# A change to a kernel

A Trainium2 kernel in raw Bass. Each change is traced through the code before it is run; then its result is given, and at the end why.

## The inputs

The reference program's inputs, by name, type and shape:

~~~text
x: float32 [3125, 128]
src: int32 [100000]
dst: int32 [100000]
edge_type_200: int32 [100000]
edge_weight1: float32 [100000, 1]
L0_gnn_V1: float32 [8, 128, 128]
L0_gnn_comp1: float32 [200, 8]
L0_gnn_loop1: float32 [128, 128]
L0_gnn_bias1: float32 [128]
L0_gnn_V2: float32 [8, 128, 128]
L0_gnn_comp2: float32 [200, 8]
L0_gnn_loop2: float32 [128, 128]
L0_gnn_bias2: float32 [128]
L1_gnn_W1: float32 [128, 128]
L1_gnn_b1: float32 [128]
L1_gnn_W2: float32 [128, 128]
L1_gnn_b2: float32 [128]
~~~

## The kernel

This version passes the check below. Parts that the changes do not touch are left out, as marked.

~~~python
from contextlib import ExitStack
import concourse.bass as bass
import numpy as np
from concourse import mybir
ALU = mybir.AluOpType
ACT = mybir.ActivationFunctionType
AX = mybir.AxisListType
F32, F16, BF16, I32, U8 = mybir.dt.float32, mybir.dt.float16, mybir.dt.bfloat16, mybir.dt.int32, mybir.dt.uint8
P = 128
N, D, E, R, NB = 3125, 128, 100000, 200, 8
GROUPS = -(-N // P)
LAST_ROWS = N - (GROUPS - 1) * P
TILES = 784
GATHERED = -(-E // P)
RAW = 7
XG = 5
QUAD = 4
QUADS = -(-GROUPS // QUAD)
PASS = 7
# ... lines 20 to 30 left out
CHUNK = 8
SLOTS_RING = 8
RING = SLOTS_RING * CHUNK
CHUNKS = TILES // CHUNK
CPG = 4
NODES = P // CPG
SRC_BLOCKS = GROUPS
# ... lines 38 to 47 left out
PE_ROW = CHUNK + 2
HALF_ROW = HALF + 1
PICK_HALVES = ((0, 13), (13, 12))
# ... lines 51 to 56 stand in the diff
TYPE_ROWS, TYPE_COLS = 125, E // 125
PAD_DST = 4000
EPS = 1e-5
def after(eng, sem, value):
    if isinstance(value, int) and value <= 0:
        return
    eng.wait_ge(sem, value)
def quad_slabs(q):
    return min(QUAD, GROUPS - q * QUAD) if isinstance(q, int) else QUAD
def is_group(g, number):
    return isinstance(g, int) and g == number
class Chain:
    def __init__(self, eng, sem, base=0):
        self.eng, self.sem, self.at, self.count = eng, sem, base, 0
    def link(self, ins):
        self.at, self.count = self.at + 1, self.count + 1
        ins.then_inc(self.sem, 1)
        self.eng.wait_ge(self.sem, self.at)
def semaphore(nc, t, ctx, name):
    if t.second_branch and t.numbers:
        return ctx.enter_context(nc.semaphore(name, num=t.numbers.pop()))
# ... lines 78 to 87 left out
def prepare(nc, io, t):
    x, src, dst, norm = io["x"], io["src"], io["dst"], io["edge_weight1"]
    with ExitStack() as ctx:
        sb = lambda n, s, d: ctx.enter_context(nc.sbuf_tensor("pre_" + n, s, d))
        sem = lambda n: ctx.enter_context(nc.semaphore("pre_" + n))
# ... lines 93 to 110 left out
        ps = lambda n: ctx.enter_context(nc.psum_tensor("pre_" + n, [P, 512], F32))
# ... lines 112 to 115 left out
        src_in, dst_in, norm_in = sem("src_in"), sem("dst_in"), sem("norm_in")
# ... lines 117 to 123 left out
        rows = (E - full) // P
# ... lines 125 to 127 left out
        def edge_loads(eng, raw, flat_dram, done):
            eng.dma_start(raw[:, 0:RAW - 1, :], flat_dram[0:full].rearrange("(c q e) -> q c e", q=P, e=P)).then_inc(done, 16)
            eng.dma_start(raw[0:rows, RAW - 1, :], flat_dram[full:full + rows * P].rearrange("(q e) -> q e", e=P)).then_inc(done, 16)
            eng.dma_start(raw[rows:rows + 1, RAW - 1, 0:tail], flat_dram[full + rows * P:E].rearrange("(q e) -> q e", q=1)).then_inc(done, 16)
        @block.sync
        def _(sp):
            for c in range(GROUPS // XG):
                g0, g1 = c * XG, min(c * XG + XG, GROUPS - 1)
                sp.dma_start(t.X[:, g0:g1, :], x[g0 * P:g1 * P, :].rearrange("(g p) d -> p g d", p=P)).then_inc(x_in[c], 16)
# ... lines 137 to 144 left out
            for l, name in enumerate(("L0_gnn_comp1", "L0_gnn_comp2")):
                for h in range(2):
                    sp.dma_start(comp[:, h, l * NB:(l + 1) * NB], io[name][h * RH:(h + 1) * RH, :]).then_inc(comp_in, 16)
            for i, name in enumerate(("L0_gnn_V1", "L0_gnn_V2")):
                sp.dma_start(t.V[i][:, :, :], io[name].rearrange("b d o -> d b o")).then_inc(w_in, 16)
            for i, name in enumerate(("L0_gnn_loop1", "L0_gnn_loop2", "L1_gnn_W1", "L1_gnn_W2")):
                sp.dma_start(t.W[i][:, :], io[name]).then_inc(w_in, 16)
            for i, name in enumerate(("L0_gnn_bias1", "L0_gnn_bias2")):
                sp.dma_start(t.bias_row[i][:, :], io[name].rearrange("(a n) -> a n", a=1)).then_inc(w_in, 16)
            for i, name in enumerate(("L1_gnn_b1", "L1_gnn_b2")):
                sp.dma_start(t.bias_all[i][:, :], io[name].rearrange("(a n) -> a n", a=1).to_broadcast([P, D])).then_inc(w_in, 16)
            sp.dma_start(t.bias_col[:, :], io["L1_gnn_b1"].rearrange("(p a) -> p a", a=1)).then_inc(w_in, 16)
# ... lines 157 to 162 left out
        def _(act):
            act.wait_ge(pads_set, 4)
            edge_loads(act, raw_src, src, src_in)
            act.dma_start(raw_type[:, :], io["edge_type_200"].rearrange("(q e) -> q e", e=TYPE_COLS)).then_inc(type_in, 16)
            def relu(c):
                act.wait_ge(scale_ready, c + 1)
                for g in range(c * XG, (c + 1) * XG):
                    ins = nc.scalar.activation(t.H[:, g, :], t.X[:, g, :], ACT.Relu, bias=shift[:, g:g + 1],
                                               scale=rstd[:, g:g + 1])
# ... lines 172 to 181 left out
            for out, pair, done in ((t.dst, ps_dst, dst_t), (t.norm, ps_norm, norm_t)):
                act.wait_ge(done, 1)
                nc.scalar.activation(out[:, 0:4 * P], pair[0][:, :], ACT.Copy).then_inc(columns_kept, 1)
                nc.scalar.activation(out[:, 4 * P:TILES], pair[1][:, 0:TILES - 4 * P], ACT.Copy).then_inc(columns_kept, 1)
# ... lines 186 to 247 left out
        def _(dve):
            v = nc.vector
            k = Chain(dve, ve)
            def finish_scale(c):
# ... lines 252 to 254 left out
                v.scalar_tensor_tensor(out=shift[:, cols], in0=mv[:, cols, 0], scalar=-1.0, in1=rstd[:, cols],
                                       op0=ALU.mult, op1=ALU.mult).then_inc(scale_ready, 1)
# ... lines 257 to 271 left out
            v.tensor_copy(t.idx[:, 4 * P:TILES], ps_src[1][:, 0:TILES - 4 * P]).then_inc(idx_table_ready, 1)
# ... lines 273 to 276 left out
            v.tensor_tensor(diag[0][:, :, :], t.ident[:, :].unsqueeze(1).to_broadcast(cols),
                            t_min[:, :].unsqueeze(2).to_broadcast(cols), ALU.mult).then_inc(low_ready, 1)
# ... lines 279 to 282 left out
            v.tensor_tensor(diag[1][:, :, :], t.ident[:, :].unsqueeze(1).to_broadcast(cols),
                            t_max[:, :].unsqueeze(2).to_broadcast(cols), ALU.mult).then_inc(high_ready, 1)
# ... lines 285 to 368 left out
class Coefficients:
    def __init__(self, nc, io, t, ctx, name):
        self.nc, self.io, self.t = nc, io, t
        sem = lambda n: semaphore(nc, t, ctx, f"{name}_{n}")
        self.etype = ctx.enter_context(nc.sbuf_tensor(f"{name}_types", [RH, 2, ET * P], U8))
        self.onehot = ctx.enter_context(nc.sbuf_tensor(f"{name}_onehot", [RH, 2, 2, ET * P], BF16))
        self.ps = ctx.enter_context(nc.psum_tensor(f"{name}_ps", [P, 512], F32))
        self.etype_in = [sem(f"types_in{s}") for s in range(4)]
        self.summed, self.sum_ready = ctx.enter_context(nc.sbuf_tensor(f"{name}_summed", [P, ET, 2 * NB], F32)), sem("sum_ready")
        self.onehot_ready, self.product_done, self.coef_ready = sem("onehot_ready"), sem("product_done"), sem("coef_ready")
    def load(self, eng, m, s):
        after(eng, self.onehot_ready, m - 1)
        count = ET * P if not isinstance(m, int) else min(ET * P, E - m * ET * P)
        rows = self.t.types_dram.rearrange("(a n) -> a n", a=1)
        eng.dma_start(self.etype[:, s % 2, 0:count], rows[:, bass.ds(m * ET * P, count)].to_broadcast([RH, count]))\
           .then_inc(self.etype_in[s], 16)
    def make_onehot(self, eng, m, quarter_m, s):
        after(eng, self.product_done, m - 1)
        eng.wait_ge(self.etype_in[s], (quarter_m + 1) * 16)
# ... lines 388 to 391 left out
    def multiply(self, eng, m, s):
        after(eng, self.coef_ready, m)
        eng.wait_ge(self.onehot_ready, m + 1)
        for e in range(ET):
            for h in range(2):
# ... lines 397 to 409 stand in the diff
class Finish:
    def __init__(self, nc, t, ctx, name, layer, whole=True):
        self.nc, self.t, self.layer, self.in_chunks = nc, t, layer, not whole
        sb = lambda n, s, d: ctx.enter_context(nc.sbuf_tensor(f"{name}_{n}", s, d))
        sem = lambda n: semaphore(nc, t, ctx, f"{name}_{n}")
        self.sem_passed = sem("passed")
# ... lines 416 to 422 stand in the diff
        if layer == 1:
            self.xs, self.r = (sb("xs", [P, P], F32), sb("r", [P, P], F32)) if whole else (t.norm[:, P:2 * P], t.norm[:, 2 * P:3 * P])
            self.hp = sb("hp", [P, P], F32) if whole else t.norm[:, 3 * P:4 * P]
            self.hn = sb("hn", [P, P], F32) if whole else t.norm[:, 4 * P:5 * P]
# ... lines 427 to 434 left out
    def hold(self, act, sem, value):
        if isinstance(value, int) and value <= 0:
            return
        act.wait_ge(sem, value)
        act.sem_inc(self.sem_passed, 1)
# ... lines 440 to 442 left out
    def act_hT(self, act, g):
        self.hold(act, self.out_done, g)
        self.hold(act, self.turned, g + 1)
        self.nc.scalar.activation(self.hT[:, :], self.ps_h[:, 0:P], ACT.Copy).then_inc(self.hT_ready, 1)
    def pe_turn(self, pe, g):
        after(pe, self.hT_ready, g)
        pe.wait_ge(self.staged, g + 1)
        self.nc.tensor.transpose(self.ps_h[:, 0:P], self.h_stage[:, :], self.t.ident[:, :]).then_inc(self.turned, 1)
# ... lines 451 to 460 left out
    def pe_turn_new(self, pe, g):
        pe.wait_ge(self.hn_ready, g + 1)
        self.nc.tensor.transpose(self.ps_h[:, P:2 * P], self.hn[:, :], self.t.ident[:, :]).then_inc(self.hn_turned, 1)
# ... lines 464 to 466 left out
    def act_relu(self, act, g, rows_dram):
        self.hold(act, self.out_done, g + 1)
        self.nc.scalar.activation(one(self.t.H, g), self.bank(g)[:, 0:P], ACT.Relu).then_inc(self.h_new, 1)
# ... lines 470 to 476 left out
    def act_hnT(self, act, g):
        self.hold(act, self.w1_done, g)
        self.hold(act, self.hn_turned, g + 1)
        self.nc.scalar.activation(self.hnT[:, :], self.ps_h[:, P:2 * P], ACT.Copy).then_inc(self.hnT_ready, 1)
# ... lines 481 to 521 left out
def relational_layer(nc, io, t, layer, rows_in, rows_out):
    name = f"rel{layer}"
    with ExitStack() as ctx:
        sb = lambda n, s, d: ctx.enter_context(nc.sbuf_tensor(f"{name}_{n}", s, d))
        sem = lambda n: semaphore(nc, t, ctx, f"{name}_{n}")
        ps = lambda n: ctx.enter_context(nc.psum_tensor(f"{name}_{n}", [P, 512], F32))
# ... lines 528 to 530 left out
        fin = Finish(nc, t, ctx, name, layer, whole=False)
        ps_z = [ps("ps_z0"), ps("ps_z1")]
        idx_ready = sem("idx_ready")
        ring_even, ring_odd = t.first_in if layer == 0 else (sem("ring_even"), sem("ring_odd"))
        consts_ready, match_ready, c_ready = sem("consts_ready"), sem("match_ready"), sem("c_ready")
# ... lines 536 to 541 left out
        if layer == 0:
            M = [sb(f"M{i}", [P, CHUNK, KEYS], BF16) for i in range(2)]
            lo = [sb(f"lo{i}", [P, CHUNK, P], BF16) for i in range(2)]
            A = [sb(f"A{i}", [P, SRC_BLOCKS, ZW], F16) for i in range(2)]
            ps_a = [ps("ps_a0"), ps("ps_a1")]
            m_ready, m_free, a_done, a_kept = sem("m_ready"), sem("m_free"), sem("a_done"), sem("a_kept")
# ... lines 548 to 553 stand in the diff
            early_done, early_kept = sem("early_done"), sem("early_kept")
# ... lines 555 to 568 stand in the diff
            if isinstance(value, int) and value <= 0:
                return
            eng.wait_ge(s, value)
            eng.sem_inc(passed, 1)
# ... lines 573 to 594 left out
        def blocks_of(u):
            first = u // QUADS * PASS if isinstance(u, int) else 0
            return first, first + PASS
        def bank(b, n):
# ... lines 599 to 609 stand in the diff
            def stage(which, c):
                n = (2, 2, 4)[which] * CHUNK
                g_.tensor_copy(idx[which][:, :], t.idx[:, bass.ds(c * CHUNK, n)]).then_inc(idx_ready, 1)
            def chunk(m, s, is_end=False, late=False):
# ... lines 614 to 626 stand in the diff
                    g_.indirect_dma_start(ring[:, s * CHUNK + i, :], None, rows_in,
# ... lines 628 to 637 stand in the diff
            with pool.Fori(1, PICKED // SLOTS_RING if layer else rounds) as m:
                for s in range(SLOTS_RING):
                    chunk(m, s)
# ... lines 641 to 643 left out
            for s in range(CHUNKS % SLOTS_RING):
                chunk(rounds, s, is_end=True, late=layer == 1)
        if layer == 0:
            @block.sync
# ... lines 648 to 653 stand in the diff
                def group(g, parity):
# ... lines 655 to 660 stand in the diff
                groups(sp, group)
                sp.wait_ge(a_kept, HALVES)
                store_slab(GROUPS - 1, (GROUPS - 1) % 2)
                sp.wait_ge(a_out, 16 * GROUPS)
        else:
            @block.sync
            def _(sp):
                def load_sources(k, s):
                    after(sp, pick_ready, 2 * (k - (SOURCES - 1)))
                    rows = io["src"].rearrange("(a n) -> a n", a=1)
                    sp.dma_start(src_row[s][:, :], rows[:, bass.ds(k * (CHUNK * P) + (CHUNK - 1) * P, P)].to_broadcast([P, P]))\
                      .then_inc(src_in[s], 16)
# ... lines 673 to 706 left out
        def _(dve):
            v = nc.vector
            if layer == 0:
                v.tensor_copy(node_ids, t.node_id[:, :]).then_inc(consts_ready, 1)
                v.tensor_copy(keys, t.iota[:, :]).then_inc(consts_ready, 1)
                dve.wait_ge(consts_ready, 2)
# ... lines 713 to 719 stand in the diff
                                nodes.unsqueeze(1).to_broadcast(shape), ALU.is_equal).then_inc(match_ready, 1)
            def build_lo(c, s):
                after(dve, m_free, c)
                shape = [P, CHUNK, P]
                v.tensor_tensor(lo[s][:, :, :], lows.unsqueeze(1).to_broadcast(shape),
                                t.src_lo[:, bass.ds(c * CHUNK, CHUNK)].unsqueeze(2).to_broadcast(shape), ALU.is_equal)
            def build_keys(c, s):
# ... lines 727 to 749 stand in the diff
                    if h == 0:
                        dve.wait_ge(src_in[s], (turn + 1) * 16)
                    after(dve, picked, 2 * c + (h - 1))
                    shape = [P, n, P]
                    v.tensor_tensor(pick[:, b0:b0 + n, :], src_row[s][:, :].unsqueeze(1).to_broadcast(shape),
                                    node_ids[:, b0:b0 + n].unsqueeze(2).to_broadcast(shape), ALU.is_equal).then_inc(pick_ready, 1)
            def keep_picked(c, s, slot):
                dve.wait_ge(picked, 2 * c + 2)
                v.tensor_reduce(ring[:, slot, :], ps_p[s][:, 0:3 * P].rearrange("p (c n) -> p n c", c=3), AX.X, ALU.add)\
                 .then_inc(row_ready, 1)
            def keep_early(u):
# ... lines 761 to 763 left out
                into = t.early[:, bass.ds(q * (QUAD * P), cols)]
                if not isinstance(u, int) or u < QUADS:
                    dve.wait_ge(row_in, (u + 1) * 16)
                    v.scalar_tensor_tensor(out=into, in0=root_row[:, 0:cols], scalar=t.bias_col[:, 0:1], in1=ps_early[:, 0:cols],
                                           op0=ALU.mult, op1=ALU.add).then_inc(early_kept, 1)
                else:
                    dve.wait_ge(early_kept, u - QUADS + 1 + EARLY_BIAS)
                    v.tensor_tensor(into, into, ps_early[:, 0:cols], ALU.add).then_inc(early_kept, 1)
            def sum_degrees(q, parity):
                dve.wait_ge(a_kept, (q * CPG + (CPG + 1)) * 2 if not is_group(q, GROUPS - 1) else HALVES)
                after(dve, deg_done, q)
                v.tensor_reduce(deg_sum[:, :], A[parity][:, :, MARGIN:MARGIN + P].rearrange("p b n -> p n b"), AX.X, ALU.add).then_inc(deg_summed, 1)
            def keep_deg(q):
                dve.wait_ge(deg_done, q + 1)
                v.tensor_scalar(t.deg[:, bass.ds(q, 1)], fin.ps_h[:, 2 * P:2 * P + 1], 1.0, None, ALU.mult).then_inc(deg_kept, 1)
            if layer == 1:
# ... lines 780 to 786 stand in the diff
                make_pick(1, 1, 0)
            def group(g, parity):
                is_first, is_last = is_group(g, 0), is_group(g, GROUPS - 1)
                for j in range(chunks_of(g)):
                    c, s = g * CPG + j, j % 2
                    if makes(g, j):
# ... lines 793 to 801 stand in the diff
                        fin.dve_norm(dve, g - 1)
                    picks_on = layer == 1 and not (isinstance(c, int) and c + 2 >= PICKED)
                    if picks_on:
                        make_pick(c + 2, (j + 2) % SOURCES, g + (j + 2) // SOURCES, (0,))
                    if layer == 1 and not (isinstance(c, int) and c + 1 >= PICKED):
                        keep_picked(c + 1, 1 - s, (parity * CPG + j + 1) % SLOTS_RING * CHUNK + CHUNK - 1)
                    if picks_on:
                        make_pick(c + 2, (j + 2) % SOURCES, g + (j + 2) // SOURCES, (1,))
                    if layer == 1 and not (isinstance(c, int) and c + 1 >= CHUNKS):
# ... lines 811 to 817 stand in the diff
                        keep_deg(g - 1)
                    if layer == 1 and j == 0 and not (isinstance(g, int) and g < 2):
                        fin.dve_parts(dve, g - 2)
                    begun = unit_of(g, j - 1) if j else (unit_of(g - 1, CPG - 1) if isinstance(g, int) else None)
# ... lines 822 to 835 left out
        def _(pe):
# ... lines 837 to 861 left out
            def sum_slab(c, s, at):
                keyed = lambda s, i: M[s][:, i, :].rearrange("p (a w) -> p a w", w=TW)
                half_at = (at[0:HALF], at[PE_ROW:PE_ROW + HALF])
                for h in range(2):
                    into = half_bank(ps_a[h])
# ... lines 867 to 881 left out
            def sum_edges(g, c, j, at):
                s, slot = j % 2, None
                n = CHUNK
# ... lines 885 to 891 stand in the diff
                after(pe, zt_kept, c)
                return clear(ps_z[1 - s], NB * CN)
            def out(q, parity):
                pe.wait_ge(zt_kept, q * CPG + (CPG + 1) if not is_group(q, GROUPS - 1) else CHUNKS)
                fin.pe_out(pe, q, ZT[parity][:, :, MARGIN:MARGIN + P])
            def degrees(q):
                pe.wait_ge(deg_summed, q + 1)
                after(pe, deg_kept, q)
                m_.matmul(fin.ps_h[:, 2 * P:2 * P + 1], deg_sum[:, :], t.ones[:, 0:1], start=True, stop=True).then_inc(deg_done, 1)
            def turn(g):
                if layer == 0:
                    after(pe, deg_kept, g)
                fin.pe_turn(pe, g)
            def pick_rows(c, s):
                after(pe, row_ready, c - 1)
                for h, (b0, n) in enumerate(PICK_HALVES):
                    pe.wait_ge(pick_ready, 2 * c + (h + 1))
                    for b in range(b0, b0 + n):
                        ins = m_.matmul(ps_p[s][:, 0:3 * P], pick[:, b, :], h_parts[:, b, :, :].rearrange("p c n -> p (c n)"),
                                        start=(b == 0), stop=(b == SRC_BLOCKS - 1))
                    ins.then_inc(picked, 1)
            clear(ps_z[0], NB * CN)
            if layer == 1:
# ... lines 915 to 918 left out
                pe.wait_ge(split_done, GROUPS // SPLIT_GROUPS)
                pick_rows(0, 0)
            def group(g, parity):
                is_first, is_last = is_group(g, 0), is_group(g, GROUPS - 1)
                for j in range(chunks_of(g)):
# ... lines 924 to 933 left out
                    if layer == 0 and j == 2 and not is_first:
                        degrees(g - 1)
                    if layer == 0:
                        sum_slab(c, j % 2, at)
                    if makes(g, j):
# ... lines 939 to 944 stand in the diff
                        early(unit_of(g, j), unit_of(g, j) % 2)
                    s, n = sum_edges(g, c, j, at)
                    first = (parity * CPG + j) * CHUNK
# ... lines 948 to 953 stand in the diff
                    if not (isinstance(c, int) and c == CHUNKS - 1):
                        next_bank(c, s)
                        m_.matmul(bank(ps_z[1 - s], NB)[:, :, 0:1], ring[:, first + CHUNK - 1, :], C[s][:, CHUNK - 1, :, bass.ds(at[CHUNK], 1)],
                                  start=False, stop=False).then_inc(edges_done, 1)
                    if layer == 1 and j == 1 and not is_first and not is_last:
                        out(g - 1, 1 - parity)
                    if unit_of(g, j) is not None and not is_last:
                        early(unit_of(g, j), unit_of(g, j) % 2 if isinstance(g, int) else parity)
                    if layer == 1 and j == 3 and not is_first:
                        fin.pe_turn_new(pe, g - 1)
                    if is_last and j == 0:
                        out(g - 1, 1 - parity)
                        if layer == 0:
                            degrees(g - 1)
                    if j == 3 or (is_last and j == 0):
                        turn(g)
                    if layer == 1 and is_last and j == 1:
                        pe.wait_ge(fin.hT_ready, GROUPS)
                        fin.pe_turn_new(pe, g - 1)
                        fin.pe_w1(pe, g - 1)
            groups(pe, group)
            out(GROUPS - 1, (GROUPS - 1) % 2)
            if layer == 0:
                degrees(GROUPS - 1)
            if layer == 1:
                fin.pe_turn_new(pe, GROUPS - 1)
                fin.pe_w1(pe, GROUPS - 1)
        @block.scalar
        def _(act):
# ... lines 983 to 1009 left out
            if layer == 1:
                act.wait_ge(plus_ready, 1)
                s_.activation(roots, roots, ACT.Sqrt).then_inc(root_ready, 1)
                act.wait_ge(roots_turned, 1)
# ... lines 1014 to 1019 stand in the diff
            def group(g, parity):
                is_first, is_last = is_group(g, 0), is_group(g, GROUPS - 1)
                for j in range(chunks_of(g)):
                    c, s = g * CPG + j, j % 2
# ... lines 1024 to 1057 left out
def dense_hidden(nc, t):
    name = "gcn0"
    with ExitStack() as ctx:
        sem = lambda n: semaphore(nc, t, ctx, f"{name}_{n}")
        ps = lambda n: ctx.enter_context(nc.psum_tensor(f"{name}_{n}", [P, 512], F32))
        wide = lambda first: flat(t.ring[:, first:first + QUAD, :])
        summed, hidden, rest = ([wide(GROUPS + QUAD * (2 * k + i)) for i in range(2)] for k in range(3))
        scale = ctx.enter_context(nc.sbuf_tensor(f"{name}_scale", [P, GROUPS], F32))
        ps_t, ps_o = t.ps_g[3:5], [ps("ps_o0"), ps("ps_o1")]
# ... lines 1067 to 1081 left out
        def _(pe):
# ... lines 1083 to 1097 left out
            def weigh(q):
                pe.wait_ge(hidden_ready, q + 1)
                after(pe, hp_ready, q - 1)
                for i in range(quad_slabs(q)):
                    ins = m.matmul(ps_o[q % 2][:, i * P:(i + 1) * P], hidden[q % 2][:, i * P:(i + 1) * P], t.W[3][:, :], start=True, stop=True)
                ins.then_inc(w_done, 1)
# ... lines 1104 to 1130 left out
        def _(dve):
            v = nc.vector
            v.tensor_tensor(scale[:, :], t.dinv[:, :], t.dinv[:, :], ALU.mult).then_inc(scale_ready, 1)
# ... lines 1134 to 1142 left out
            def scaled(q):
                dve.wait_ge(w_done, q + 1)
                v.tensor_tensor(t.HP[1][:, own(q), :], by_slab(ps_o[q % 2], q),
                                scale[:, own(q)].unsqueeze(2).to_broadcast([P, quad_slabs(q), P]), ALU.mult).then_inc(hp_ready, 1)
# ... lines 1147 to 1161 left out
        sb = lambda n, s, d: ctx.enter_context(nc.sbuf_tensor(f"{name}_{n}", s, d))
        sem = lambda n: semaphore(nc, t, ctx, f"{name}_{n}")
# ... lines 1164 to 1211 left out
class DenseTail:
    def __init__(self, nc, t, ctx, name, last):
        self.nc, self.t, self.last = nc, t, last
        sem = lambda n: semaphore(nc, t, ctx, f"{name}_{n}")
        self.z_ready, self.passed = sem("z_ready"), sem("waits_passed")
        self.layer = 1 if last else 0
        if not last:
            sb = lambda n, s, d: ctx.enter_context(nc.sbuf_tensor(f"{name}_{n}", s, d))
            ps = lambda n: ctx.enter_context(nc.psum_tensor(f"{name}_{n}", [P, 512], F32))
# ... lines 1221 to 1232 left out
        ins = self.scale_add(v, g, z, t.bias_all[self.layer][:, :])
# ... lines 1234 to 1244 left out
    def hold(self, act, sem, value):
        if isinstance(value, int) and value <= 0:
            return
        act.wait_ge(sem, value)
        act.sem_inc(self.passed, 1)
    def store(self, act, g, z, out, done):
        rows = LAST_ROWS if isinstance(g, int) and g == GROUPS - 1 else P
        self.hold(act, self.z_ready, g + 1)
        act.dma_start(out[bass.ds(g * P, rows), :], z[0:rows, :]).then_inc(done, 16)
    def act(self, act, g, slot):
        hold = lambda sem, value: self.hold(act, sem, value)
# ... lines 1256 to 1289 left out
def any_order_coefficients(nc, io, t):
    with ExitStack() as ctx:
        co = Coefficients(nc, io, t, ctx, "any_coef")
# ... lines 1293 to 1316 left out
        sb = lambda n, s, d: ctx.enter_context(nc.sbuf_tensor(f"{name}_{n}", s, d))
        sem = lambda n: semaphore(nc, t, ctx, f"{name}_{n}")
        self.idx, self.rows = sb("idx", [P, 1], I32), sb("rows", [P, D], F32)
        self.match = sb("match", [P, P], F32)
        self.idx_ready, self.landed, self.done, self.passed = sem("idx_ready"), sem("landed"), sem("done"), sem("pool_waits_passed")
# ... lines 1322 to 1345 left out
def any_order_relational(nc, t, layer, rows_in, rows_out):
    name = f"any_rel{layer}"
    with ExitStack() as ctx:
        ps = lambda n: ctx.enter_context(nc.psum_tensor(f"{name}_{n}", [P, 512], F32))
        C = ctx.enter_context(nc.sbuf_tensor(f"{name}_C", [P, NB, P], F32))
        fin = Finish(nc, t, ctx, name, layer)
# ... lines 1352 to 1395 left out
        def _(dve):
# ... lines 1397 to 1400 left out
            with dve.Fori(0, GROUPS) as g:
# ... lines 1402 to 1404 left out
                with dve.Fori(0, TILES) as tile:
                    n = g * TILES + tile
                    way.one_hot(dve, g, tile, n)
                    shape = [P, NB, P]
                    v.tensor_tensor(C[:, :, :], way.match[:, :].unsqueeze(1).to_broadcast(shape),
                                    t.coef[layer][:, bass.ds(tile, 1), :].rearrange("p a b -> p (a b)").unsqueeze(2).to_broadcast(shape),
                                    ALU.mult).then_inc(way.factor_ready, 1)
# ... lines 1412 to 1425 left out
def any_order_gcn(nc, t, layer, rows_in, rows_out, out):
    name = f"any_gcn{layer}"
    last = layer == 1
    with ExitStack() as ctx:
        z = ctx.enter_context(nc.sbuf_tensor(f"{name}_z", [P, P], F32))
        ps_g = ctx.enter_context(nc.psum_tensor(f"{name}_ps_g", [P, 512], F32))
# ... lines 1432 to 1443 left out
        def _(pe):
            pe.sem_inc(way.done, 1)
            def group(g):
                with pe.Fori(0, TILES) as tile:
# ... lines 1448 to 1450 left out
                    nc.tensor.matmul(ps_g[:, 0:P], way.match[:, :], way.rows[:, :], start=True, stop=True).then_inc(way.done, 1)
                if not last:
# ... lines 1453 to 1455 left out
                    nc.tensor.matmul(tail.ps_o[:, 0:P], tail.zT[:, :], t.W[3][:, :], start=True, stop=True).then_inc(tail.w_done, 1)
# ... lines 1457 to 1495 left out
def program(nc, io, out, force_slow=False):
    t = Tensors()
    t.numbers, t.first_branch, t.second_branch = [], False, False
    with ExitStack() as ctx:
        sb = lambda n, s, d: ctx.enter_context(nc.sbuf_tensor(n, s, d))
# ... lines 1501 to 1511 left out
        t.dst, t.norm = sb("dst_table", [P, TILES], F32), sb("norm_table", [P, TILES], F32)
# ... lines 1513 to 1522 left out
        t.first_in = [ctx.enter_context(nc.semaphore(n)) for n in ("ring_even", "ring_odd")]
# ... lines 1524 to 1534 left out
        left = lambda c, n, s, d: c.enter_context(nc.sbuf_tensor(n, s, d))
        t.HP, t.S = [None, None], [None, None]
        t.first_branch = True
        with nc.If(slow == 0):
            with ExitStack() as parts:
                t.a_in = [semaphore(nc, t, parts, f"slab_in{s}") for s in range(SLOTS)]
                t.last_in = [semaphore(nc, t, parts, f"last_blocks_in{q}") for q in range(QUADS)]
                t.ps_c = parts.enter_context(nc.psum_tensor("dve_bank", [P, 512], F32))
# ... lines 1543 to 1549 stand in the diff
                    t.early = right(parts, "early_sums", [P, GROUPS * P], F32)
                    t.S[0] = right(parts, "hp0_parts", [P, GROUPS, 3, D], BF16)
                    t.early_slots = [right(parts, f"early_slot{s}", [P, QUAD, PASS, P], F16) for s in range(2)]
                    relational_layer(nc, io, t, 1, t.h2_dram, None)
# ... lines 1554 to 1556 left out
                t.ps_g = [parts.enter_context(nc.psum_tensor(f"ps_g{s}", [P, 512], F32)) for s in range(SLOTS)]
# ... lines 1558 to 1572 left out
def kernel(**inputs):
# ... lines 1574 to 1578 left out
    arrays, io = {}, {}
    for name in _INS:
        a = _np.ascontiguousarray(inputs[name])
        arrays[f"in_{name}_dram"] = a
        io[name] = nc.dram_tensor(f"in_{name}_dram", a.shape, _mybir.dt.from_np(a.dtype), kind="ExternalInput").ap()
# ... lines 1584 to 1587 left out
~~~

## The check

Each version is built for the chip and then run in the instruction-level simulator with its race detector on. The run must end, and the outputs must be finite and agree with the reference within bounds. A version can fail by a data race, a semaphore race, a deadlock, NaN or inf, wrong values, a read of memory that it has not written, or a refusal by the build. The simulator fills memory that was never written with NaN and refuses most reads of bytes that still belong to an earlier tile.

## Change 1, to the kernel above

~~~diff
--- before.py
+++ after.py
@@ -51,6 +51,8 @@
 PICKED = 22 * CPG
 SOURCES = 4
 SPLIT_GROUPS = 5
+FIRST_PICK, END_PICK = CPG + 1, CHUNKS - 2
+COEF_RING = 8
 ET = 8
 ET_CHUNKS = TILES // ET
 RH = R // 2
@@ -397,13 +399,14 @@
                 ins = self.nc.tensor.matmul(self.ps[:, e * 6 * NB:(e + 1) * 6 * NB], self.onehot[:, s, h, e * P:(e + 1) * P],
                                             flat(self.t.comp[:, h, :, :]), start=(h == 0), stop=(h == 1))
         ins.then_inc(self.product_done, 1)
-    def scale(self, eng, m):
+    def scale(self, eng, m, slot=None):
         eng.wait_ge(self.product_done, m + 1)
         self.nc.vector.tensor_reduce(self.summed[:, :, :], self.ps[:, 0:ET * 6 * NB].rearrange("p (e c n) -> p e n c", c=3, n=2 * NB),
                                      AX.X, ALU.add).then_inc(self.sum_ready, 1)
         eng.wait_ge(self.sum_ready, m + 1)
         for l in range(2):
-            ins = self.nc.vector.tensor_tensor(self.t.coef[l][:, bass.ds(m * ET, ET), :],
+            into = self.t.coef[l][:, bass.ds(m * ET if l or slot is None else slot * ET, ET), :]
+            ins = self.nc.vector.tensor_tensor(into,
                                                self.summed[:, :, :].rearrange("p e (l b) -> p l e b", l=2)[:, l, :, :],
                                                self.t.norm[:, bass.ds(m * ET, ET)].unsqueeze(2).to_broadcast([P, ET, NB]), ALU.mult)
         ins.then_inc(self.coef_ready, 1)
@@ -416,7 +419,7 @@
         self.ZT = sb("ZT", [P, NB, P], F32) if whole else None
         self.h_stage, self.hT = sb("h_stage", [P, P], F32), sb("hT", [P, P], F32)
         self.ps_h = ctx.enter_context(nc.psum_tensor(f"{name}_ps_h", [P, 512], F32))
-        self.ps_o = ctx.enter_context(nc.psum_tensor(f"{name}_ps_o", [P, 512], F32))
+        self.ps_o = self.ps_h[:, 3 * P:4 * P] if layer == 0 and not whole else ctx.enter_context(nc.psum_tensor(f"{name}_ps_o", [P, 512], F32))
         self.ps_last = self.ps_o
         self.staged, self.turned, self.hT_ready = sem("staged"), sem("turned"), sem("hT_ready")
         self.out_done, self.h_new, self.rows_out = sem("out_done"), sem("h_new"), sem("rows_out")
@@ -548,6 +551,7 @@
             deg_done, deg_kept, a_out = sem("deg_done"), sem("deg_kept"), sem("a_out")
             deg_sum, deg_summed = sb("deg_sum", [P, P], F32), sem("deg_summed")
             co = Coefficients(nc, io, t, ctx, name)
+            sources, ps_p = 2, [ps("ps_p")]
         else:
             ps_early = ps("ps_early")
             early_in, row_in = [sem(f"early_in{s}") for s in range(2)], sem("root_row_in")
@@ -555,14 +559,14 @@
             root_row = sb("root_row", [P, QUAD * P], F32)
             roots, roots_t = t.norm[:, 5 * P:5 * P + GROUPS], t.norm[0:GROUPS, 0:P]
             plus_ready, root_ready, roots_turned, roots_kept, roots_out = (sem(n) for n in ("plus_ready", "root_ready", "roots_turned", "roots_kept", "roots_out"))
-            src_row, pick = [sb(f"src_row{i}", [P, P], I32) for i in range(SOURCES)], sb("pick", [P, SRC_BLOCKS, P], BF16)
-            h_parts = sb("h_parts", [P, SRC_BLOCKS, 3, P], BF16)
-            h_rest = t.dst[:, 0:SPLIT_GROUPS * P].rearrange("p (g n) -> p g n", n=P)
-            ps_p = [ps("ps_p0"), ps("ps_p1")]
+            sources, ps_p = SOURCES, [ps("ps_p0"), ps("ps_p1")]
             fin.ps_last = ps_p[PICKED % 2]
-            src_in = [sem(f"src_row_in{i}") for i in range(SOURCES)]
-            split_chain, split_done = sem("split_chain"), sem("split_done")
-            pick_ready, picked, row_ready = sem("pick_ready"), sem("picked"), sem("row_ready")
+        src_row, pick = [sb(f"src_row{i}", [P, P], I32) for i in range(sources)], sb("pick", [P, SRC_BLOCKS, P], BF16)
+        h_parts = sb("h_parts", [P, SRC_BLOCKS, 3, P], BF16)
+        h_rest = t.dst[:, 0:SPLIT_GROUPS * P].rearrange("p (g n) -> p g n", n=P)
+        src_in = [sem(f"src_row_in{i}") for i in range(sources)]
+        split_chain, split_done = sem("split_chain"), sem("split_done")
+        pick_ready, picked, row_ready = sem("pick_ready"), sem("picked"), sem("row_ready")
         block = ctx.enter_context(nc.Block())
         AHEAD = 6
         def hold(eng, s, value):
@@ -599,11 +603,18 @@
             return b[:, 0:n * CN].rearrange("p (a n) -> p a n", n=CN)
         def half_bank(b):
             return b[:, 0:SRC_BLOCKS * HN].rearrange("p (a n) -> p a n", n=HN)
-        GATHERS = CHUNK - layer
-        def landings(half, late):
+        def first_picks(c):
+            return isinstance(c, int) and FIRST_PICK <= c < END_PICK and c % 2 == 1
+        def number(g, j):
+            return 2 * g - 2 + j // 2
+        def gathers(s, late=False):
+            return CHUNK if late else CHUNK - (1 if layer == 1 else s % 2)
+        def landings(half, s, late=False):
             if layer == 1 and late:
-                return PICKED // 2 * (GATHERS * 16) + (half - PICKED // 2) * (CHUNK * 16)
-            return half * (GATHERS * 16)
+                return PICKED // 2 * (gathers(s) * 16) + (half - PICKED // 2) * (CHUNK * 16)
+            if layer == 0 and s % 2 == 1:
+                return half * (CHUNK * 16) if isinstance(half, int) and half < 3 else half * (gathers(s) * 16) + 2 * 16
+            return half * (gathers(s) * 16)
         @block.gpsimd
         def _(pool):
             g_ = nc.gpsimd
@@ -614,13 +625,13 @@
                 c = m * SLOTS_RING + s
                 hold(pool, edges_done, c - (SLOTS_RING - 1))
                 landed = (ring_even, ring_odd)[s % 2]
-                hold(pool, landed, landings(m * (SLOTS_RING // 2) + s // 2, late))
+                hold(pool, landed, landings(m * (SLOTS_RING // 2) + s // 2, s, late))
                 if s in (0, 2, 4):
                     hold(pool, idx_ready, m * 3 + (s // 2 - 2))
                 if not is_end and s in (0, 2, 6):
                     stage({0: 1, 2: 2, 6: 0}[s], c + 2)
                 which, start = (s // 2, s % 2) if s < 4 else (2, s - 4)
-                for i in range(CHUNK if late else GATHERS):
+                for i in range(gathers(s, late)):
                     if isinstance(c, int) and c * CHUNK + i >= GATHERED:
                         break
                     n = start * CHUNK + i
@@ -628,10 +639,10 @@
                                           bass.IndirectOffsetOnAxis(ap=idx[which][:, n:n + 1], axis=0)).then_inc(landed, 16)
             for c in range(FIRST_TILES // CHUNK if layer == 0 else 0, SLOTS_RING):
                 landed = (ring_even, ring_odd)[c % 2]
-                hold(pool, landed, c // 2 * GATHERS * 16)
+                hold(pool, landed, landings(c // 2, c))
                 if c == SLOTS_RING - 2:
                     stage(0, SLOTS_RING)
-                for i in range(c * CHUNK, c * CHUNK + GATHERS):
+                for i in range(c * CHUNK, c * CHUNK + gathers(c)):
                     g_.indirect_dma_start(ring[:, i, :], None, rows_in, bass.IndirectOffsetOnAxis(ap=t.idx[:, i:i + 1], axis=0))\
                       .then_inc(landed, 16)
             rounds = CHUNKS // SLOTS_RING
@@ -648,6 +659,12 @@
             def _(sp):
                 for m in range(AHEAD):
                     co.load(sp, m, m % 4)
+                def load_sources(g, j):
+                    k, s = number(g + 1, j), j // 2
+                    after(sp, pick_ready, 2 * k - 2)
+                    rows = io["src"].rearrange("(a n) -> a n", a=1)
+                    sp.dma_start(src_row[s][:, :], rows[:, bass.ds((g * CPG + (CPG + j)) * (CHUNK * P) + (CHUNK - 1) * P, P)].to_broadcast([P, P]))\
+                      .then_inc(src_in[s], 16)
                 def store_slab(q, parity):
                     sp.dma_start(t.A_dram[bass.ds(q, 1), :, :].rearrange("a p (b n) -> (a p) b n", n=P),
                                  A[parity][:, :, MARGIN:MARGIN + P]).then_inc(a_out, 16)
@@ -655,6 +672,8 @@
                     for j in range(chunks_of(g)):
                         if makes(g, j):
                             co.load(sp, g * CPG + (j + AHEAD), (j + AHEAD) % 4)
+                        if j % 2 == 1 and not (isinstance(g, int) and not first_picks((g + 1) * CPG + j)):
+                            load_sources(g, j)
                         if j == 1 and not is_group(g, 0):
                             sp.wait_ge(a_kept, (g * CPG + 1) * 2)
                             store_slab(g - 1, 1 - parity)
@@ -713,7 +732,7 @@
                 for m in range(AHEAD):
                     co.make_onehot(dve, m, m // 4, m % 4)
                     if m:
-                        co.scale(dve, m - 1)
+                        co.scale(dve, m - 1, m - 1)
             def match_nodes(c, s):
                 shape = [P, CHUNK, TW]
                 v.tensor_tensor(match[s], t.rel[:, bass.ds(c * CHUNK, CHUNK)].unsqueeze(2).to_broadcast(shape),
@@ -727,23 +746,24 @@
                 shape = [P, CHUNK, KEYS]
                 v.tensor_tensor(M[s][:, :, :], keys.unsqueeze(1).to_broadcast(shape),
                                 t.key[:, bass.ds(c * CHUNK, CHUNK)].unsqueeze(2).to_broadcast(shape), ALU.is_equal).then_inc(m_ready, 1)
-            def weigh(c, s):
+            def weigh(c, s, slot=0):
                 after(dve, edges_done, c - 1)
                 if layer == 0:
                     dve.wait_ge(co.coef_ready, c + 1)
                 dve.wait_ge(match_ready, c + 1)
                 shape = [P, CHUNK, NB, TW]
+                first = slot * CHUNK if layer == 0 else c * CHUNK
                 v.tensor_tensor(C[s][:, :, :, :], match[s].unsqueeze(2).to_broadcast(shape),
-                                t.coef[layer][:, bass.ds(c * CHUNK, CHUNK), :].unsqueeze(3).to_broadcast(shape), ALU.mult).then_inc(c_ready, 1)
-            def split_rows():
-                k = Chain(dve, split_chain)
-                for g0 in range(0, GROUPS, SPLIT_GROUPS):
+                                t.coef[layer][:, bass.ds(first, CHUNK), :].unsqueeze(3).to_broadcast(shape), ALU.mult).then_inc(c_ready, 1)
+            def split_rows(k, pieces):
+                for g0 in (piece * SPLIT_GROUPS for piece in pieces):
                     part = lambda i: h_parts[:, g0:g0 + SPLIT_GROUPS, i, :]
                     whole = t.H[:, g0:g0 + SPLIT_GROUPS, :]
                     k.link(v.tensor_scalar(part(0), whole, 1.0, None, ALU.mult))
                     k.link(v.tensor_tensor(h_rest, whole, part(0), ALU.subtract))
                     k.link(v.tensor_scalar(part(1), h_rest, 1.0, None, ALU.mult))
                     v.tensor_tensor(part(2), h_rest, part(1), ALU.subtract).then_inc(split_done, 1)
+            split_chains = Chain(dve, split_chain)
             def make_pick(c, s, turn, halves=(0, 1)):
                 for h in halves:
                     b0, n = PICK_HALVES[h]
@@ -780,7 +800,7 @@
                 dve.sem_inc(early_kept, EARLY_BIAS)
                 v.tensor_scalar(roots, t.deg[:, :], 1.0, None, ALU.add).then_inc(plus_ready, 1)
                 make_pick(0, 0, 0)
-                split_rows()
+                split_rows(split_chains, range(GROUPS // SPLIT_GROUPS))
                 match_nodes(0, 0)
                 weigh(0, 0)
                 keep_picked(0, 0, CHUNK - 1)
@@ -793,9 +813,19 @@
                         co.make_onehot(dve, c + AHEAD, g + (j + AHEAD) // 4, (j + AHEAD) % 4)
                     if layer == 0:
                         match_nodes(c, s)
+                        if j % 2 == 0 and not (isinstance(g, int) and not first_picks(c + 1)):
+                            make_pick(number(g, j + 1), j // 2, g - 1, (1,))
                         build_lo(c, s)
-                        weigh(c, s)
+                        weigh(c, s, parity * CPG + j)
                         build_keys(c, s)
+                        if is_first and j < 3:
+                            split_rows(split_chains, ((0, 1), (2, 3), (4,))[j])
+                        if j % 2 == 1:
+                            if not (isinstance(g, int) and not first_picks(c)):
+                                keep_picked(number(g, j), 0, (parity * CPG + j) * CHUNK + CHUNK - 1)
+                            ahead = (g, 3) if j == 1 else (g + 1, 1)
+                            if not (isinstance(g, int) and not first_picks(c + 2)):
+                                make_pick(number(*ahead), ahead[1] // 2, ahead[0] - 1, (0,))
                     if layer == 1 and j == 2 and not is_first:
                         fin.dve_x(dve, g - 1)
                     if layer == 1 and j == 3 and not is_first:
@@ -811,7 +841,7 @@
                         match_nodes(c + 1, 1 - s)
                         weigh(c + 1, 1 - s)
                     if layer == 0 and not (isinstance(c, int) and c + AHEAD - 1 >= ET_CHUNKS):
-                        co.scale(dve, c + (AHEAD - 1))
+                        co.scale(dve, c + (AHEAD - 1), (parity * CPG + j + AHEAD - 1) % COEF_RING)
                     if layer == 0 and j == 1 and not is_first and not is_last:
                         sum_degrees(g - 1, 1 - parity)
                     if layer == 0 and j == 3 and not is_first:
@@ -885,7 +915,7 @@
                 if isinstance(c, int) and c == CHUNKS - 1:
                     n = GATHERED - c * CHUNK
                 late = layer == 1 and isinstance(c, int) and c >= PICKED
-                pe.wait_ge((ring_even, ring_odd)[s], landings(g * (CPG // 2) + (j // 2 + 1), late) - 16 * max(0, (CHUNK if late else GATHERS) - n))
+                pe.wait_ge((ring_even, ring_odd)[s], landings(g * (CPG // 2) + (j // 2 + 1), j, late) - 16 * max(0, gathers(j, late) - n))
                 pe.wait_ge(c_ready, c + 1)
                 return s, n
             def next_bank(c, s):
@@ -939,6 +969,10 @@
                         co.multiply(pe, c + AHEAD, j % 2)
                     if layer == 1 and not (isinstance(c, int) and c + 1 >= PICKED):
                         pick_rows(c + 1, 1 - j % 2)
+                    if layer == 0 and j % 2 == 0 and not (isinstance(g, int) and not first_picks(c + 1)):
+                        if is_group(g, 1) and j == 0:
+                            pe.wait_ge(split_done, GROUPS // SPLIT_GROUPS)
+                        pick_rows(number(g, j + 1), 0)
                     if layer == 1 and j == 0 and not (isinstance(g, int) and g < 2):
                         fin.pe_w1(pe, g - 2)
                     if is_last and unit_of(g, j) is not None:
@@ -948,6 +982,8 @@
                     for i in range(n):
                         if layer == 1 and i == CHUNK - 1 and not (isinstance(c, int) and c >= PICKED):
                             pe.wait_ge(row_ready, c + 1)
+                        if layer == 0 and i == CHUNK - 1 and j % 2 == 1 and not (isinstance(c, int) and not first_picks(c)):
+                            pe.wait_ge(row_ready, number(g, j) + 1)
                         ins = m_.matmul(bank(ps_z[s], NB)[:, :, bass.ds(at[i], TW)], ring[:, first + i, :], C[s][:, i, :, :],
                                         start=False, stop=(i == n - 1))
                     ins.then_inc(z_done, 1)
@@ -1014,6 +1050,8 @@
                 s_.activation(roots_t, ps_early[0:GROUPS, 0:P], ACT.Copy).then_inc(roots_kept, 1)
             def finish(q, rows):
                 if layer == 0:
+                    if is_group(q, 0):
+                        hold(act, split_done, GROUPS // SPLIT_GROUPS)
                     fin.act_relu(act, q, rows_out)
                 else:
                     fin.act_x(act, q)
@@ -1543,7 +1581,7 @@
                 with ExitStack() as edges:
                     t.coef = [None, left(edges, "coef1", [P, TILES, NB], F32)]
                     with ExitStack() as first_layer:
-                        t.coef[0] = left(first_layer, "coef0", [P, TILES, NB], F32)
+                        t.coef[0] = left(first_layer, "coef0", [P, COEF_RING * CHUNK, NB], F32)
                         relational_layer(nc, io, t, 0, t.h1_dram, t.h2_dram)
                     first_only.close()
                     t.HP = [None, t.ring[:, 0:GROUPS, :]]
~~~

### Trace

1. Hunks in order.
- Constants: FIRST_PICK=5, END_PICK=96, COEF_RING=8.
- `scale` gains `slot` for `coef[0]`.
- In layer 0 `ps_o` becomes `ps_h[:, 3*P:4*P]`.
- Layer 0 gets one `ps_p` bank and two sources. `src_row`, `pick`, `h_parts`, `h_rest` (on `t.dst`) and the pick semaphores become common to both layers.
- `first_picks`, `number`, `gathers` and `landings` are new or altered, and the Pool loops use `gathers` and `landings`.
- Sync: `load_sources` in layer 0.
- DVE: ring slots for `scale` and `weigh`, split rows in pieces, `make_pick`, `keep_picked`.
- PE: the landing wait, `pick_rows`, a `row_ready` wait.
- ACT: a `split_done` hold.
- `coef0` shrinks to 64 tiles.

2. Coefficient ring. The preamble writes m=0..4 to slots 0..4. At chunk c the DVE runs `weigh(c, s, parity*CPG+j)` and later `co.scale(c+5, ..., (parity*CPG+j+5)%8)`. For c=0 that is read slot 0, write slot 5. For c=3 it is write slot 0, whose reader was chunk 0. For c=92, c+5=97 goes to slot 1 while chunk 92 reads slot 4. Before its write, `scale` waits on `sum_ready` of a later DVE instruction than that reader. `weigh` waits on `coef_ready >= c+1`. Sound.

3. Pick numbering. Chunk 5 is (1,1), number 0. Chunk 7 is number 1. Chunk 95 is (23,3), number 45. DVE at g=0, j=3 makes half 0 of pick 0 with turn 0. At g=1, j=0 it makes half 1. At g=1, j=1 it keeps pick 0 in row (4+1)*8+7=47, which is chunk 5's last row, then makes half 0 of pick 1 (source 1, turn 0). At j=3, pick 2 uses source 0, turn 1. At g=23, j=3, c+2=97 is refused. The numbers agree.

4. Sources. `load_sources(g, j)` has k=2g+j//2 and waits for `pick_ready >= 2k-2`, so pick k-2 has finished with the slot. The last load, g=22, j=3, is chunk 95 and ends at 98304, inside 100000. Group 23 would ask for chunks 97 and 99 if g were symbolic. The body of `groups` is left out, but `load` needs an integer m for m=97, issued at g=22, so groups from 22 on must be integers.

5. Landing counts. Chunks 1 and 3 gather 8, and later odd chunks gather 7. Half 2 is 256. Half 3 is 3*112+32=368=256+112. At m=1, s=1, half 4 is 480=128+128+112+112. Chunk 97 has n=6: 49*112+32-16=5504, against 256+46*112+96=5504. Even chunks give half*128. This needs chunk 3 to be gathered in full before the layer; `FIRST_TILES` is left out. Layer 1 keeps 7 gathers before the late part.

6. Is one `ps_p` bank enough when `pick_rows` waits on `row_ready` only by `after(pe, row_ready, c - 1)`? Pick k needs pick k-1 kept, that is `row_ready >= k`. The PE's preceding odd chunk ran `pe.wait_ge(row_ready, number(g, j) + 1)` with number k-1, which is k. PE program order carries that wait. Closed. The ring row being written was last read by chunk c-8, while `weigh(c)` already waited for `edges_done >= c-1`.

7. Could the pieces wait on one another? DVE at chunk 5 waits for `picked >= 2`. PE does pick 0 during chunk 4, needing `m_ready` for chunk 4 and `pick_ready` 2, both given by DVE in chunk 4. `co.multiply(10)` needs `coef_ready` 10, given by `scale(9)` in chunk 4. `degrees` needs DVE's j=1 work, and that work needs only PE's j=0. No cycle in the printed lines.

8. Split. Five pieces fall at j=0,1,2 of group 0. PE waits for 5 at g=1 and ACT waits for 5 before `finish(0)` overwrites `t.H`. This needs g=1 as an integer, which layer 1's `g < 2` tests also need. `h_rest` overwrites `t.dst` in layer 0; printed layer 0 lines use `t.rel`, `t.key` and `t.src_lo`, and aliases in the left-out lines cannot be checked. `prepare` applies Relu to all 128 partitions of each `t.H` group, so the last group is written.

9. Space. PSUM in layer 0: `dve_bank`, `ps_h`, two `ps_z`, two `ps_a`, `co.ps`, `ps_p`, eight banks. SBUF: `coef0` falls from 25088 to 2048 bytes; `src_row` 1024, `pick` 6400 and `h_parts` 19200 come in, net +3584. The total cannot be formed.

10. Shared bank. `ps_h` is [P,512] F32, exactly one 2 KiB bank. Now columns 0:128 hold the turn, 256 the degree and 384:512 the output. Who keeps engines apart in it? For turn against degree, `turn` has `after(pe, deg_kept, g)`, so DVE's read ends before PE writes. That guard was drawn per bank, since the columns differ. For output against degree, the last group at j=0 issues:
`out(g - 1, 1 - parity)`
`degrees(g - 1)`
`out(23)` raises `out_done` to 24. ACT's `act_relu` holds on `out_done >= 24` and reads `self.bank(g)[:, 0:P]`, in layer 0 columns 384:512 of this bank. PE next runs `degrees(23)`, which waits for `deg_summed >= 24` and `deg_kept >= 23`, then writes column 256 of the same bank.

11. Does either wait imply the Relu read is over? `deg_summed` comes from `sum_degrees`, which waits on `a_kept` and `deg_done`. `deg_kept >= 23` is the previous group's DVE read. Neither needs `h_new` 24. The tail repeats it: `out(GROUPS - 1, ...)` then `degrees(GROUPS - 1)`, with `a_kept >= HALVES` and `deg_kept >= 24` behind it. Nothing printed links the ACT read of output 24 to that matmul. The Trainium skill's PSUM page says two engines on one bank and quadrant collide even at disjoint columns, and that guards must go by bank. Here all four quadrants are shared.

12. DVE's `keep_deg(q)` waits for `deg_done` and reads column 256 while ACT may still read the output columns; the same page counts read against read as a collision. Before the change the output had its own bank, so neither pair met. Values are not harmed through the bits: `start=True` in `degrees` follows a complete output group, and the page says only bits are cleared, not data.

13. Weighing. Gather counts, pick order, the coefficient ring and the single `ps_p` bank hold up. The output moved into the `ps_h` bank without a wait on `h_new` before `degrees`, leaving PE write against ACT read, and DVE read against ACT read, unordered. The forecast is a PSUM bank conflict. The doubt is whether left-out ACT lines or the detector's granularity let it through; SBUF space is a lesser doubt.

Verdict before the run: it fails with a data race (chance of passing: 37 in 100).

### Result

The version failed with a data race.

~~~text
PsumBankConflict: PSUM bank conflict (core 0): Activation READ(rel0_ps_h) and the earlier PE WRITE(rel0_ps_h) both use PSUM bank 1, partitions 0-31, and nothing orders them: the earlier instruction is PE instruction #396 and engine Activation is only synchronized with PE instructions through #393.
Prior Instruction I-3418 :  PE Matmult wait:S[rel0_deg_summed]>=1 out=[dt.float32@rel0_ps_h_set+256:[[512, 128], [1, 1]]] in=[dt.float32@ones_set:[[128, 128], [1, 1]], dt.float32@rel0_deg_sum_set:[[128, 128], [1, 128]]] start_tensor_calc=True stop_tensor_calc=True tile_size=(128, 128) tile_position=(0, 0)  update:S[rel0_deg_done]++1
Current Instruction I-8595 : ACT Activation out=[dt.float32@H_set:[[3200, 128], [1, 128]]] in=[dt.float32@rel0_ps_h_set+384:[[512, 128], [1, 128]], 0, 1, 0] func=ActivationFunctionType.Relu  update:S[rel0_h_new]++1
~~~

## Trying a fix

Steps 10 and 11 found this pair. PE #396 is `degrees(0)` (`rel0_deg_summed` >= 1, column 256); ACT I-8595 is the Relu of group 0 at column 384, synchronized with PE only through #393. `degrees` needs `h_new`, and `out` needs `hT_ready` for the same bank.

~~~diff
--- before.py
+++ after.py
@@ -924,7 +924,10 @@
             def out(q, parity):
                 pe.wait_ge(zt_kept, q * CPG + (CPG + 1) if not is_group(q, GROUPS - 1) else CHUNKS)
+                if layer == 0:
+                    pe.wait_ge(fin.hT_ready, q + 1)
                 fin.pe_out(pe, q, ZT[parity][:, :, MARGIN:MARGIN + P])
             def degrees(q):
                 pe.wait_ge(deg_summed, q + 1)
+                pe.wait_ge(fin.h_new, q + 1)
                 after(pe, deg_kept, q)
                 m_.matmul(fin.ps_h[:, 2 * P:2 * P + 1], deg_sum[:, :], t.ones[:, 0:1], start=True, stop=True).then_inc(deg_done, 1)
@@ -962,6 +965,4 @@
                     if layer == 0 and j == 1 and not is_first and not is_last:
                         out(g - 1, 1 - parity)
-                    if layer == 0 and j == 2 and not is_first:
-                        degrees(g - 1)
                     if layer == 0:
                         sum_slab(c, j % 2, at)
@@ -1002,4 +1003,6 @@
                         if layer == 0:
                             degrees(g - 1)
+                    if layer == 0 and j == 3 and not is_first:
+                        degrees(g - 1)
                     if j == 3 or (is_last and j == 0):
                         turn(g)
~~~

Relu now precedes the degree matmul, hence also DVE's read and the next turn; `out` follows the hT read. Moving `degrees` to the end of j=3 lets ACT keep that group's chunks at j=0 to j=2 first, and DVE reaches `keep_deg` only after giving PE chunk j=3. The main risk is a deadlock in the last group, if left-out ACT lines place Relu 23 after chunk 97. A later fault may also be hidden. Chance of passing: 66 in 100.

The patched version passed the check.

The run confirms that `pe.wait_ge(fin.h_new, q + 1)` with the later `degrees` call ends the conflict without a deadlock; the patched version was not run on a chip. It cures the fault and keeps the shared bank, giving up overlap of the degree product with the Relu. That `out` "needs `hT_ready`", and that `degrees` had to move to j=3, are guesses at left-out lines. No run tested either hunk alone.

## Why change 1 failed

The rule that decides the case is the Trainium skill's PSUM page's and the check's: engines are kept apart by bank and quadrant, not by column. In the earlier kernel the output had its own `ps_o` bank, so `degrees` needed no wait for the Relu. For q=0 even `after(pe, deg_kept, 0)` returns at once. A chip would be harmed if they overlap: the PSUM page reports a collision error and mostly wrong data for the reader (not run).

The trace in hindsight. The forecast was right. Steps 10 and 11 decided it. They traced the last group and the tail, while the message names the first group: the hazard stands from there. The ordinary layer 0 call of `out`, at j=1, is printed only in the diff of the fix; the call of `degrees` at j=2 stood in the kernel. The DVE read of step 12 against the Relu is a second pair from the same cause. The patched version orders it too, since `keep_deg` waits for `deg_done`, which `degrees` raises after the Relu. Step 5 rested on the unprinted `FIRST_TILES`, step 8 on unseen aliases of `t.dst`, step 9 on a total that cannot be formed. Both versions built, so space is settled. The patched version passed with the picks, coefficient ring and `t.dst` reuse unchanged, so the simulator accepts them.

To carry over. When a tensor is moved into columns of a PSUM bank already in use, list each engine's accesses to the whole bank from the first group on, and require that a wait, or a chain of waits, orders every two accesses by different engines that share a quadrant of the bank, even where the columns differ.
